# A change to a kernel

A Trainium2 kernel in Tile. Each change is traced through the code before it is run; then its result is given, and at the end why.

## The inputs

From the reference program:

~~~python
kernel_name = 'mk_seq_preln_d2_jaxref_r4_c1d18b'
~~~

The reference program's inputs, by name, type and shape:

~~~text
L0_attn_x: float32 [4, 1024, 256]
L0_attn_w_attn: float32 [256, 768]
L0_attn_b_attn: float32 [768]
L0_attn_w_proj: float32 [256, 256]
L0_attn_b_proj: float32 [256]
L0_ffn_router_w: float32 [256, 4]
L0_ffn_router_b: float32 [4]
L0_ffn_wq: float32 [4, 256, 256]
L0_ffn_bq: float32 [4, 256]
L0_ffn_wk: float32 [4, 256, 256]
L0_ffn_bk: float32 [4, 256]
L0_ffn_wv: float32 [4, 256, 256]
L0_ffn_bv: float32 [4, 256]
L0_ffn_wo: float32 [4, 256, 256]
L0_ffn_bo: float32 [4, 256]
L1_attn_Wq: float32 [256, 256]
L1_attn_Wk: float32 [256, 256]
L1_attn_Wv: float32 [256, 256]
L1_attn_Wo: float32 [256, 256]
L1_ffn_gate_w: float32 [256, 64]
L1_ffn_shared_gate_w: float32 [256, 1]
L1_ffn_shared_gate_up_w: float32 [256, 1024]
L1_ffn_shared_down_w: float32 [512, 256]
L1_ffn_expert_gate_up_w: float32 [64, 256, 256]
L1_ffn_expert_down_w: float32 [64, 128, 256]
~~~

## The kernel

This version passes the check below. Parts that the changes do not touch are left out, as marked.

~~~python
from contextlib import ExitStack
import numpy as np
import concourse.bass as bass
import concourse.tile as tile
from concourse import mybir
from concourse.masks import make_identity
from concourse._compat import with_exitstack
F32 = mybir.dt.float32
BF16 = mybir.dt.bfloat16
U32 = mybir.dt.uint32
I32 = mybir.dt.int32
AF = mybir.ActivationFunctionType
ALU = mybir.AluOpType
AX = mybir.AxisListType
PSUM = bass.MemoryType.PSUM
DRAM = bass.MemoryType.DRAM
P = 128
B, T, C = 4, 1024, 256
H, HD = 16, 16
VW = HD + 1
NG = 4
NT = T // P
NTOK = B * T
# ... lines 24 to 26 left out
EPS = 1e-5
NEG = -1.0e12
ROW_BIAS = 16
ROW_MAX = 17
GAP = 4
XW = C + E1
NROW = NTOK + CAP
def interleave(a, b):
    streams = [s for s in (a, b) if s is not None]
    while streams:
        for s in list(streams):
            try:
                next(s)
            except StopIteration:
                streams.remove(s)
class Kernel:
    def __init__(self, ctx, tc, ins, out):
        self.tc, self.nc, self.ins, self.out = tc, tc.nc, ins, out
        nc = self.nc
        self.const = ctx.enter_context(tc.tile_pool(name="const", bufs=1))
        self.xpool = ctx.enter_context(tc.tile_pool(name="x", bufs=1))
        self.npool = ctx.enter_context(tc.tile_pool(name="xnT", bufs=2))
        self.small = ctx.enter_context(tc.tile_pool(name="small", bufs=2))
        self.lnp = ctx.enter_context(tc.tile_pool(name="ln", bufs=3))
        self.x = []
        self.xnT_of = {}
        for b in range(B):
            t = self.xpool.tile([P, NT, C], F32, tag=f"x{b}", name=f"x{b}")
            queue = nc.scalar if b else nc.sync
            queue.dma_start(out=t, in_=ins["x"][b].rearrange("(i p) c -> p i c", p=P))
            self.x.append(t)
        self.ident = self.const.tile([P, P], F32, tag="ident", name="ident")
        make_identity(nc, self.ident)
        self.ones = self.const.tile([1, P], F32, tag="ones", name="ones")
        nc.gpsimd.memset(self.ones, 1.0)
    def layernorm(self, b, ps, rows=None, pool=None):
        for _ in self.norm(b, ps, rows, pool):
            pass
        return self.xnT_of[b]
    def norm(self, b, ps, rows=None, pool=None):
        nc = self.nc
        x = self.x[b]
        mv = self.small.tile([P, NT, 2], F32, tag="mv", name="mv")
        for i in range(NT):
            st = self.small.tile([P, 6], F32, tag="st", name="st")
            nc.vector.bn_stats(st, x[:, i, :])
            nc.vector.bn_aggr(mv[:, i, :], st)
        rstd = self.small.tile([P, NT], F32, tag="rstd", name="rstd")
        nc.vector.tensor_scalar(rstd, mv[:, :, 1], EPS, None, ALU.add)
        nc.scalar.activation(rstd, rstd, AF.Sqrt)
        nc.vector.reciprocal(rstd, rstd)
        shift = self.small.tile([P, NT], F32, tag="shift", name="shift")
        nc.vector.scalar_tensor_tensor(shift, mv[:, :, 0], -1.0, rstd, ALU.mult, ALU.mult)
        xnT = (pool or self.npool).tile([P, 2, T], F32, tag="xnT", name="xnT")
        for h in range(2):
            pt = ps.tile([P, 2, 4, P], F32, tag="s", name="pt")
            for q in range(4):
                i = 4 * h + q
                if rows is None:
                    xn = self.lnp.tile([P, C], F32, tag="xn", name="xn")
                else:
                    xn = rows[:, i, 0:C]
                nc.gpsimd.tensor_scalar(
                    xn, x[:, i, :], rstd[:, i : i + 1], shift[:, i : i + 1], ALU.mult, ALU.add
                )
                for c in range(2):
                    nc.tensor.transpose(pt[:, c, q, :], xn[:, c * P : (c + 1) * P], self.ident)
            nc.scalar.copy(
                xnT[:, :, h * 512 : (h + 1) * 512], pt.rearrange("p c q t -> p c (q t)")
# ... lines 96 to 99 left out
    def open_attention(self, ctx):
        tc, nc = self.tc, self.nc
        self.ps = ctx.enter_context(tc.tile_pool(name="ps", bufs=2, space=PSUM))
        self.ps_m = ctx.enter_context(tc.tile_pool(name="ps_m", bufs=3, space=PSUM))
        self.ps_av = ctx.enter_context(tc.tile_pool(name="ps_av", bufs=1, space=PSUM))
        self.qk = ctx.enter_context(tc.tile_pool(name="qk", bufs=3))
        self.pp = ctx.enter_context(tc.tile_pool(name="pp", bufs=6))
        self.p2 = ctx.enter_context(tc.tile_pool(name="p2", bufs=2))
        held = ctx.enter_context(tc.tile_pool(name="held", bufs=1))
        self.v_buf, self.mx_buf = [], []
        for k in range(2):
            v = held.tile([P, NT, H * VW + 32 - VW], F32, tag=f"v{k}", name=f"v{k}")
            nc.gpsimd.memset(v, 1.0)
            self.v_buf.append(v)
            m = held.tile([P, 4, 4, 32], F32, tag=f"mx{k}", name=f"mx{k}")
            nc.vector.memset(m, 0.0)
            self.mx_buf.append(m)
        self.n_v = self.n_mx = 0
        self.ident_b = held.tile([P, P], BF16, tag="ident_b", name="ident_b")
        nc.vector.tensor_copy(self.ident_b, self.ident)
        self.mask_qk = held.tile([P, P], BF16, tag="mask_qk", name="mask_qk")
        self.mask_kq = held.tile([P, P], BF16, tag="mask_kq", name="mask_kq")
        for m, step in ((self.mask_qk, -1), (self.mask_kq, 1)):
            nc.gpsimd.memset(m, 0.0)
            nc.gpsimd.affine_select(
                m, m, pattern=[[step, P]], compare_op=ALU.is_ge, fill=NEG, base=0,
                channel_multiplier=-step,
            )
    def next_v(self):
        self.n_v += 1
        return self.v_buf[self.n_v % 2]
    def project(self, w, g, xnT, name, n=NT):
        nc = self.nc
        pt = self.ps.tile([P, 2, 512], F32, tag="s", name=name)
        for h in range((n + 3) // 4):
            wd = min(512, n * P - h * 512)
            for c in range(2):
                nc.tensor.matmul(
                    pt[:, h, 0:wd],
                    lhsT=w[:, c, g * P : (g + 1) * P],
# ... lines 140 to 142 left out
                )
        return pt.rearrange("p h t -> p (h t)")[:, 0 : n * P]
    def project_v(self, w, xnT, v, n=NT):
        nc = self.nc
        for h in range((n + 3) // 4):
            m = min(4, n - 4 * h)
            pt = self.ps.tile([P, 4, C], F32, tag="s", name="pv")
            for q in range(m):
                i = 4 * h + q
                for c in range(2):
                    nc.tensor.matmul(
                        pt[:, q, :],
                        lhsT=xnT[:, c, i * P : (i + 1) * P],
# ... lines 156 to 164 left out
    def out_bias(self, pool, tag, bv, bo, wo):
        nc = self.nc
        col = self.p2.tile([P, 2], F32, tag="bcol", name="bcol")
        nc.sync.dma_start(out=col, in_=bv.rearrange("o (c p) -> p (o c)", p=P))
        rep = self.p2.tile([P, 2, P], F32, tag="brep", name="brep", bufs=1)
        nc.vector.tensor_copy(rep, col.unsqueeze(2).to_broadcast([P, 2, P]))
        row = self.p2.tile([P, C], F32, tag="brow", name="brow", bufs=1)
        nc.sync.dma_start(out=row, in_=bo.to_broadcast([P, C]))
        pb = self.ps_m.tile([P, 512], F32, tag="t", name="pbias")
        for c in range(2):
            nc.tensor.matmul(
                pb[:, 0:C], lhsT=rep[:, c, :], rhs=wo[:, c, :], start=(c == 0), stop=(c == 1)
            )
        out = pool.tile([P, C], F32, tag=tag, name="bias")
        nc.vector.tensor_tensor(out, pb[:, 0:C], row, ALU.add)
        return out
    def add_bias(self, b, bias):
        x = self.x[b]
        self.nc.gpsimd.tensor_tensor(x, x, bias.unsqueeze(1).to_broadcast([P, NT, C]), ALU.add)
    def units_of(self, job, causal):
        n = job["n"]
        first = n if n <= 4 else (n + 1) // 2
        halves = [(0, first * P)] + ([(first * P, (n - first) * P)] if n > first else [])
        units = []
        for g in range(NG):
            for k, (at, w) in enumerate(halves):
                nq = w // P
                u = dict(job=job, g=g, k=k, q0=at, nq=nq, es={}, last=k == len(halves) - 1)
                parts = halves[: k + 1] if causal else halves
                u["n_half"] = len(parts)
                u["max"] = [
                    (q, half, pair) for q in range(nq) for half in range(len(parts)) for pair in range(2)
                ]
                u["halves"] = parts
                u["n_kt"] = (at + w) // P if causal else n
                u["exp"] = [(kt, pair) for kt in range(u["n_kt"]) for pair in (1, 0)]
                units.append(u)
        return units
    def both(self, a, b, causal):
        nc = self.nc
        masks, after = [], []
        if a is not None:
            u, (q, half, pair) = a
            qa, ka = u["qk"]
            q0 = u["q0"] + q * P
            k0, w = u["halves"][half]
            diag = causal and half == u["k"]
            if diag:
                w = q0 + P - k0
            s = self.ps.tile([P, 2, 512], F32, tag="s", name="s1")
            for jj in range(2):
                r = 32 * (2 * pair + jj)
                nc.tensor.matmul(
                    s[:, jj, 0:w],
                    lhsT=qa[r : r + 32, q0 : q0 + P],
                    rhs=ka[r : r + 32, k0 : k0 + w],
                    start=True,
                    stop=not diag,
                )
                if diag:
                    masks.append((s[:, jj, w - P : w], self.mask_qk))
            mx = u["mx"][:, q, 2 * pair : 2 * pair + 2, half]
            after.append(
                lambda s=s, w=w: nc.vector.tensor_reduce(mx, s[:, :, 0:w], AX.X, ALU.max)
            )
        if b is not None:
            u, (kt, pair) = b
            qa, ka = u["qk"]
            diag = causal and kt * P >= u["q0"]
            q0 = kt * P - u["q0"] if diag else 0
            end = u["nq"] * P
            e = self.pp.tile([P, 2, 512], F32, tag="e", name="e")
            u["es"].setdefault(kt, {})[pair] = e, q0
            for jj in range(2):
                r = 32 * (2 * pair + jj)
                t = self.ps_m.tile([P, 512], F32, tag="t", name="s2")
                nc.tensor.matmul(
                    t[:, 0 : end - q0],
                    lhsT=ka[r : r + 32, kt * P : (kt + 1) * P],
                    rhs=qa[r : r + 32, u["q0"] + q0 : u["q0"] + end],
                    start=True,
                    stop=not diag,
                )
                if diag:
                    masks.append((t[:, 0:P], self.mask_kq))
                after.append(
                    lambda e=e, t=t, jj=jj: nc.scalar.activation(
                        e[:, jj, 0 : end - q0], t[:, 0 : end - q0], AF.Exp
                    )
                )
        for at, mask in masks:
            nc.tensor.matmul(at, lhsT=self.ident_b, rhs=mask, start=False, stop=True)
        for f in after:
            f()
    def set_max(self, u):
        nc = self.nc
        nq = u["nq"]
        self.n_mx += 1
        m = self.mx_buf[self.n_mx % 2]
        nc.vector.tensor_reduce(
            m[:, 0:nq, :, ROW_MAX], u["mx"][:, 0:nq, :, 0 : u["n_half"]], AX.X, ALU.max, negate=True
        )
        yield
        yield
        pm = self.ps_m.tile([P, 512], F32, tag="t", name="pm")
        for q in range(nq):
            nc.tensor.transpose(
                pm[:, q * P : (q + 1) * P], m[:, q].rearrange("p h r -> p (h r)"), self.ident
            )
        part = u["qk"][0][:, u["q0"] : u["q0"] + nq * P]
        nc.vector.tensor_tensor(part, pm[:, 0 : nq * P], part, ALU.add)
        yield
    def times_v(self, u, kt, half):
        nc = self.nc
        if kt == 0 and half == 0:
            u["av"] = self.ps_av.tile([P, 512], F32, tag="av", name="av")
        pairs = u["es"][kt] if half == 0 else u["es"].pop(kt)
        v = u["job"]["v"]
        end = u["nq"] * P
        for j in range(4):
            e, q0 = pairs[j // 2]
            mid = q0 + (end - q0 + P) // (2 * P) * P
            c0, c1 = (q0, mid) if half == 0 else (mid, end)
            if c0 == c1:
                continue
            c = (4 * u["g"] + j) * VW
            nc.tensor.matmul(
                u["av"][32 * j : 32 * j + 32, c0:c1],
                lhsT=v[:, kt, c : c + 32],
                rhs=e[:, j % 2, c0 - q0 : c1 - q0],
                start=(kt == 0 and half == 0),
                stop=(kt == u["n_kt"] - 1),
                skip_group_check=True,
            )
    def divide(self, u):
        nc = self.nc
        g, nq, i0 = u["g"], u["nq"], u["q0"] // P
        avs = self.p2.tile([P, 512], F32, tag="avs", name="avs")
        nc.scalar.copy(avs[:, 0 : nq * P], u["av"][:, 0 : nq * P])
        yield
        pt = self.ps_m.tile([P, 4, 4, 32], F32, tag="t", name="py")
        for q in range(nq):
            nc.tensor.transpose(
                pt[:, q].rearrange("p h r -> p (h r)"), avs[:, q * P : (q + 1) * P], self.ident
            )
        rec = self.p2.tile([P, 4, 4], F32, tag="rec", name="rec")
        nc.vector.reciprocal(rec[:, 0:nq], pt[:, 0:nq, :, HD])
        nc.vector.tensor_tensor(
            u["job"]["y"][:, i0 : i0 + nq, 64 * g : 64 * (g + 1)].rearrange(
                "p q (h d) -> p q h d", d=HD
            ),
            pt[:, 0:nq, :, 0:HD],
            rec[:, 0:nq].unsqueeze(3).to_broadcast([P, nq, 4, HD]),
            ALU.mult,
        )
        yield
    def project_out(self, y, wo, give, n=NT):
        nc = self.nc
        yield
        for h in range((n + 3) // 4):
            m = min(4, n - 4 * h)
            pt = self.ps.tile([P, 4, 2, P], F32, tag="s", name="pyT")
            for q in range(m):
                for c in range(2):
                    nc.tensor.transpose(
                        pt[:, q, c, :], y[:, 4 * h + q, c * P : (c + 1) * P], self.ident
                    )
            yT = self.pp.tile([P, 4, 2, P], F32, tag="e", name="yT")
            nc.scalar.copy(yT[:, 0:m], pt[:, 0:m])
            yield
            po = self.ps.tile([P, 4, C], F32, tag="s", name="po")
            for q in range(m):
                for c in range(2):
                    nc.tensor.matmul(
                        po[:, q, :], lhsT=yT[:, q, c, :], rhs=wo[:, c, :],
                        start=(c == 0), stop=(c == 1),
# ... lines 341 to 343 left out
    def add_to_x(self, b):
        def give(i, m, po):
            xs = self.x[b][:, i : i + m, :]
            self.nc.vector.tensor_tensor(xs, po, xs, ALU.add)
        return give
    def run_attention(self, jobs, causal):
        with self.tc.manual_schedule(engines={mybir.EngineType.PE}):
            self._run_attention(jobs, causal)
    def _run_attention(self, jobs, causal):
        units = [u for job in jobs for u in self.units_of(job, causal)]
        ahead, behind, starts = [], [], {}
        for u in units:
            u["first"] = len(ahead)
            ahead += [(u, s, k == len(u["max"]) - 1) for k, s in enumerate(u["max"])]
            behind += [(u, s, k == len(u["exp"]) - 1) for k, s in enumerate(u["exp"])]
        unit = max(len(u["max"]) for u in units)
        lead = unit + min(GAP, unit)
        if len(units) == NG * len(jobs):
            lead = min(lead, 2 * unit - 1)
        running = []
        def begin(name, u, parts, now=False):
            if now:
                next(parts)
            running.append(parts)
            u[name] = parts
        def settle(parts):
            for _ in parts:
                pass
            if parts in running:
                running.remove(parts)
        def prepare(u):
            yield from u["job"]["prepare"](u["job"])
        def divide(u):
            parts = self.divide(u)
            next(parts)
            yield
            if "y" not in u["job"]:
                if ended:
                    settle(ended[-1])
                u["job"]["y"] = self.p2.tile([P, NT, C], F32, tag="y", name="y", bufs=1)
            yield from parts
        def make_qk(u):
            yield from u["job"]["make_qk"](u["job"], u["g"])
        def values(u):
            yield from u["job"]["values"](u["job"])
        def finish(u):
            for o in units:
                if o["job"] is u["job"]:
                    settle(o["divide"])
            yield from u["job"]["finish"](u["job"])
        held = []
        ended, divides = [], []
        before = 0
        for u in units:
            if u["k"]:
                continue
            if u["g"] == 0:
                at = max(u["first"] - 24, before)
                before = u["first"]
                starts.setdefault(at, []).append(("prepare", u, prepare))
            at = max(0, u["first"] - 6)
            if held[2:]:
                at = max(at, min(u["first"], held[-3] + lead))
            starts.setdefault(at, []).append(("make", u, make_qk))
            held.append(u["first"] + sum(len(o["max"]) for o in units if o["job"] is u["job"] and o["g"] == u["g"]))
        late = []
        for tick in range(len(ahead) + lead + 4):
            for name, u, f in starts.pop(tick, ()):
                begin(name, u, f(u))
            a = ahead[tick] if tick < len(ahead) else None
            b = behind[tick - lead] if 0 <= tick - lead < len(behind) else None
            if a is not None and "mx" not in a[0]:
                u = a[0]
                if u["k"] == 0:
                    if u["g"] == 0:
                        settle(u["prepare"])
                        begin("valued", u["job"], values(u))
                    settle(u["make"])
                u["qk"] = u["job"]["qk", u["g"]]
                u["mx"] = self.p2.tile([P, 4, 4, 2], F32, tag="mx", name="mx")
            if b is not None and b[1][0] == 0:
                settle(b[0]["set_max"])
            self.both(a and a[:2], b and b[:2], causal)
            if a is not None and a[2]:
                begin("set_max", a[0], self.set_max(a[0]), True)
            while late and late[0][0] <= tick:
                _, u, kt, half = late.pop(0)
                if (u["g"], u["k"], kt, half) == (0, 0, 0, 0):
                    settle(u["job"]["valued"])
                self.times_v(u, kt, half)
                if kt == u["n_kt"] - 1 and half == 1:
                    if divides[1:]:
                        settle(divides[-2])
                    begin("divide", u, divide(u), True)
                    divides.append(u["divide"])
                    if u["g"] == NG - 1 and u["last"]:
                        begin("finish", u, finish(u))
                        ended.append(u["finish"])
            if b is not None and len(b[0]["es"][b[1][0]]) == 2:
                late += [(tick + 2 + h, b[0], b[1][0], h) for h in range(2)]
            for _ in range((len(running) + 3) // 4):
                parts = running.pop(0)
                if next(parts, self) is not self:
                    running.append(parts)
        assert not late
        while running:
            settle(running[0])
    def load_w(self, pool, name, src, width):
        t = pool.tile([P, 2, width], F32, tag=name, name=name)
        self.nc.sync.dma_start(out=t, in_=src.rearrange("(c p) n -> p c n", p=P))
        return t
    def load_row(self, pool, name, src):
        t = pool.tile([1, C], F32, tag=name, name=name)
        self.nc.sync.dma_start(out=t, in_=src)
        return t
    def layer0_attn(self):
        tc, nc, ins = self.tc, self.nc, self.ins
# ... lines 461 to 465 left out
        bq = rp.tile([P, NG], F32, tag="a_bq", name="bq")
        bk = rp.tile([P, NG], F32, tag="a_bk", name="bk")
# ... lines 468 to 471 left out
        kc = self.p2.tile([P, T], F32, tag="kc", name="kc")
# ... lines 473 to 475 left out
        for b in range(B):
            def prepare(job, b=b):
                yield from self.norm(b, self.ps)
                job["xnT"] = self.xnT_of[b]
                self.add_bias(b, bias)
            def values(job):
                job["v"] = self.next_v()
                yield from self.project_v(wv, job["xnT"], job["v"])
            def make_qk(job, g):
                qa = self.qk.tile([P, T], F32, tag="qa", name="qa")
                ka = self.qk.tile([P, T], F32, tag="ka", name="ka")
# ... lines 487 to 493 left out
                nc.vector.scalar_tensor_tensor(
                    ka, pk, bk[:, g : g + 1], kc, ALU.add, ALU.add
                )
                yield
            def finish(job, b=b):
                yield from self.project_out(job["y"], wo, self.add_to_x(b))
                yield from self.route0(b)
            jobs.append(dict(n=NT, prepare=prepare, make_qk=make_qk, values=values, finish=finish))
        self.run_attention(jobs, causal=True)
    def open_ffn(self, ctx):
        tc = self.tc
        self.r1 = ctx.enter_context(tc.tile_pool(name="r1", bufs=1))
        self.rows = ctx.enter_context(tc.tile_pool(name="rows", bufs=2))
        self.w1 = ctx.enter_context(tc.tile_pool(name="w1", bufs=2))
        dram = ctx.enter_context(tc.tile_pool(name="d1", bufs=1, space=DRAM))
        self.xc = [dram.tile([E0 * T, C], F32, tag=f"xc{b}", name=f"xc{b}") for b in range(B)]
        self.routed = {}
    def ffn_constants(self):
        nc, ins, rp = self.nc, self.ins, self.r1
        self.rw = rp.tile([P, 2, E0], F32, tag="rw", name="rw")
        nc.sync.dma_start(out=self.rw, in_=ins["r_w"].rearrange("(c p) e -> p c e", p=P))
        self.rb = rp.tile([1, E0], F32, tag="rb", name="rb")
        nc.sync.dma_start(out=self.rb, in_=ins["r_b"])
        self.f_bq = rp.tile([P, E0, NG], F32, tag="bq", name="bq")
        self.f_bk = rp.tile([P, E0, NG], F32, tag="bk", name="bk")
# ... lines 519 to 521 left out
        self.n_of = rp.tile([1, B, E0], F32, tag="n_of", name="n_of")
        zeros = rp.tile([P, C], F32, tag="zeros", name="zeros")
        nc.gpsimd.memset(zeros, 0.0)
        for b in range(B):
            nc.sync.dma_start(
                out=self.xc[b].rearrange("(i p) c -> p i c", p=P),
                in_=zeros.unsqueeze(1).to_broadcast([P, E0 * NT, C]),
            )
        self.before = rp.tile([P, P], F32, tag="before", name="before")
        nc.gpsimd.memset(self.before, 1.0)
        nc.gpsimd.affine_select(
            self.before, self.before, pattern=[[1, P]], compare_op=ALU.is_gt, fill=0.0, base=0,
            channel_multiplier=-1,
        )
        self.allones = rp.tile([P, P], F32, tag="allones", name="allones")
        nc.gpsimd.memset(self.allones, 1.0)
        self.place = rp.tile([P, T], F32, tag="place", name="place")
        nc.gpsimd.iota(
            self.place, pattern=[[1, T]], base=0, channel_multiplier=0,
            allow_small_or_imprecise_dtypes=True,
        )
        self.base = rp.tile([P, E0], F32, tag="base", name="base")
        nc.gpsimd.iota(
            self.base, pattern=[[T, E0]], base=0, channel_multiplier=0,
            allow_small_or_imprecise_dtypes=True,
        )
        self.tiles = rp.tile([1, NT], F32, tag="tiles", name="tiles")
        nc.gpsimd.iota(
            self.tiles, pattern=[[P, NT]], base=0, channel_multiplier=0,
            allow_small_or_imprecise_dtypes=True,
        )
        self.neg = rp.tile([P, 1], F32, tag="neg", name="neg")
        nc.sync.dma_start(out=self.neg, in_=ins["neg_rows"])
    def route0(self, b):
        nc, rp, sm = self.nc, self.r1, self.small
        rows = self.rows.tile([P, NT, C], F32, tag="rows", name="rows")
# ... lines 558 to 560 left out
        pl = self.ps_m.tile([P, 512], F32, tag="t", name="pl")
        lg = pl[:, 0 : NT * E0].rearrange("p (i e) -> p i e", e=E0)
        for i in range(NT):
            for c in range(2):
                nc.tensor.matmul(
                    lg[:, i, :], lhsT=xnT[:, c, i * P : (i + 1) * P], rhs=self.rw[:, c, :],
                    start=(c == 0), stop=False,
                )
            nc.tensor.matmul(lg[:, i, :], lhsT=self.ones, rhs=self.rb, start=False, stop=True)
        pr = sm.tile([P, NT, E0], F32, tag="pr", name="pr")
        self.softmax(pr, lg, E0)
        rank = sm.tile([P, NT, E0], F32, tag="rank", name="rank")
        nc.vector.memset(rank, 0.0)
        cmp = sm.tile([P, NT], F32, tag="cmp", name="cmp")
        for e in range(E0):
            for o in range(E0):
                if o == e:
                    continue
                nc.vector.tensor_tensor(
                    cmp, pr[:, :, o], pr[:, :, e], ALU.is_ge if o < e else ALU.is_gt
                )
                nc.vector.tensor_tensor(rank[:, :, e], rank[:, :, e], cmp, ALU.add)
        mem = sm.tile([P, NT, E0], F32, tag="mem", name="mem")
        nc.vector.tensor_scalar(mem, rank, 1.5, None, ALU.is_lt)
        counts = sm.tile([P, NT + 1, E0], F32, tag="counts", name="counts")
        nc.gpsimd.memset(counts[:, 0, :], 0.0)
        for i in range(NT):
            nc.gpsimd.tensor_tensor(counts[:, i + 1, :], counts[:, i, :], mem[:, i, :], ALU.add)
        yield
        yield
        pc = self.ps_m.tile([P, 512], F32, tag="t", name="pc")
        nb = NT * E0
        nc.tensor.matmul(
            pc[:, 0:nb], lhsT=self.before, rhs=mem.rearrange("p i e -> p (i e)"),
            start=True, stop=False,
        )
        nc.tensor.matmul(
            pc[:, 0:nb], lhsT=self.allones, rhs=counts[:, 0:NT, :].rearrange("p i e -> p (i e)"),
            start=False, stop=True,
        )
        nc.tensor.matmul(
            pc[:, nb : nb + E0], lhsT=self.allones, rhs=counts[:, NT, :], start=True, stop=True
        )
        cnt = rp.tile([P, E0], F32, tag=f"cnt{b}", name="cnt")
        nc.vector.tensor_copy(cnt, pc[:, nb : nb + E0])
        more = sm.tile([1, E0, NT], F32, tag="more", name="more")
        nc.vector.tensor_tensor(
            more, cnt[0:1, :].unsqueeze(2).to_broadcast([1, E0, NT]),
            self.tiles.unsqueeze(1).to_broadcast([1, E0, NT]), ALU.is_gt,
        )
        nc.vector.tensor_reduce(self.n_of[:, b, :], more, AX.X, ALU.add)
        at = sm.tile([P, NT, E0], F32, tag="at", name="at")
        nc.vector.tensor_tensor(
            at, pc[:, 0:nb].rearrange("p (i e) -> p i e", e=E0),
            self.base.unsqueeze(1).to_broadcast([P, NT, E0]), ALU.add,
        )
        dest = rp.tile([P, NT, 2], U32, tag=f"dest{b}", name="dest")
        wt = rp.tile([P, NT, 2], F32, tag=f"wt{b}", name="wt")
        df = sm.tile([P, NT, 2], F32, tag="df", name="df")
        for k in range(2):
            for out, val in ((df, at), (wt, pr)):
                t = sm.tile([P, NT, E0], F32, tag="of_k", name="of_k")
                nc.vector.scalar_tensor_tensor(t, rank, float(k), val, ALU.is_equal, ALU.mult)
                nc.vector.tensor_reduce(out[:, :, k], t, AX.X, ALU.add)
        nc.vector.tensor_copy(dest, df)
        for i in range(NT):
# ... lines 627 to 634 left out
    def softmax(self, out, logits, n):
        nc = self.nc
        m = self.small.tile([P, NT], F32, tag="sm_m", name="sm_m")
        nc.vector.tensor_reduce(m, logits, AX.X, ALU.max)
        nc.vector.tensor_tensor(out, logits, m.unsqueeze(2).to_broadcast([P, NT, n]), ALU.subtract)
        nc.scalar.activation(out, out, AF.Exp)
        nc.vector.tensor_reduce(m, out, AX.X, ALU.add)
        nc.vector.reciprocal(m, m)
        nc.vector.tensor_tensor(out, out, m.unsqueeze(2).to_broadcast([P, NT, n]), ALU.mult)
    def layer0_ffn(self):
        tc, nc, ins = self.tc, self.nc, self.ins
        nf = self.small.tile([1, E0], F32, tag="nf", name="nmax")
        nc.vector.tensor_reduce(nf, self.n_of.rearrange("o b e -> o e b"), AX.X, ALU.max)
        n_tiles = self.r1.tile([1, E0], I32, tag="n", name="n")
        nc.vector.tensor_copy(n_tiles, nf)
        def load(e):
            wp = self.w1
            return dict(
                q=self.load_w(wp, "wq", ins["f_wq"][e], 512),
                k=self.load_w(wp, "wk", ins["f_wk"][e], 512),
                v=self.load_w(wp, "wv", ins["f_wv"][e], C),
                o=self.load_w(wp, "wo", ins["f_wo"][e], C),
            )
# ... lines 658 to 672 left out
    def expert0(self, b, e, n, w, bias):
        nc = self.nc
        cnt = self.routed[b]["cnt"]
        def prepare(job):
            rows = self.rows.tile([P, NT, C], F32, tag="rows", name="xr")
# ... lines 678 to 681 left out
            kc = self.p2.tile([P, T], F32, tag="kc", name="kc")
# ... lines 683 to 688 left out
            xT = self.npool.tile([P, 2, T], F32, tag="xnT", name="xT")
            for h in range((n + 3) // 4):
                m = min(4, n - 4 * h)
                pt = self.ps.tile([P, 2, 4, P], F32, tag="s", name="pt")
# ... lines 693 to 703 left out
        def values(job):
            job["v"] = self.next_v()
            yield from self.project_v(w["v"], job["xnT"], job["v"], n)
        def make_qk(job, g):
            qa = self.qk.tile([P, T], F32, tag="qa", name="qa")
            ka = self.qk.tile([P, T], F32, tag="ka", name="ka")
# ... lines 710 to 721 left out
        def give(i, m, po):
            os = self.pp.tile([P, 4, C], F32, tag="e", name="os")
            nc.vector.tensor_tensor(
                os[:, 0:m], po, bias.unsqueeze(1).to_broadcast([P, m, C]), ALU.add
            )
            r0 = e * T + i * P
            nc.gpsimd.dma_start(
                out=self.xc[b][r0 : r0 + m * P, :].rearrange("(i p) c -> p i c", p=P), in_=os[:, 0:m]
            )
# ... lines 731 to 734 left out
    def combine0(self, b):
        nc, r = self.nc, self.routed[b]
        for i in range(NT):
            for k in range(2):
                g = self.lnp.tile([P, C], F32, tag="xn", name="g")
# ... lines 740 to 747 left out
    def layer1_attn(self):
        tc, nc, ins = self.tc, self.nc, self.ins
        with tc.tile_pool(name="w2", bufs=1) as wp:
# ... lines 751 to 756 left out
            cos = wp.tile([P, T], F32, tag="cos", name="cos")
            sin = wp.tile([P, T], F32, tag="sin", name="sin")
            one = wp.tile([P, 1], F32, tag="one", name="one")
# ... lines 760 to 763 left out
            for b in range(B):
                def prepare(job, b=b):
                    yield from self.norm(b, self.ps)
                    job["xnT"] = self.xnT_of[b]
                def values(job):
                    job["v"] = self.next_v()
                    yield from self.project_v(wv, job["xnT"], job["v"])
                def make_qk(job, g):
                    xnT = job["xnT"]
                    qa = self.qk.tile([P, T], F32, tag="qa", name="qa")
                    ka = self.qk.tile([P, T], F32, tag="ka", name="ka")
                    job["qk", g] = qa, ka
                    for a, w, ws in ((qa, wq, wqs), (ka, wk, wks)):
                        t = self.p2.tile([P, T], F32, tag="kc", name="rot")
# ... lines 778 to 794 left out
    def layer1_ffn(self):
        tc, nc, ins, out = self.tc, self.nc, self.ins, self.out
        with ExitStack() as ctx:
            ps = ctx.enter_context(tc.tile_pool(name="ps3", bufs=2, space=PSUM))
            psb = ctx.enter_context(tc.tile_pool(name="ps3b", bufs=1, space=PSUM))
            wp = ctx.enter_context(tc.tile_pool(name="w3", bufs=1))
            ep = ctx.enter_context(tc.tile_pool(name="e3", bufs=4))
            p2 = ctx.enter_context(tc.tile_pool(name="p3", bufs=2))
            p4 = ctx.enter_context(tc.tile_pool(name="p4", bufs=4))
            rp = ctx.enter_context(tc.tile_pool(name="r3", bufs=1))
            xp = ctx.enter_context(tc.tile_pool(name="xnT3", bufs=B))
            dp = ctx.enter_context(tc.tile_pool(name="d3", bufs=1, space=DRAM))
            xd = dp.tile([NROW, XW], F32, tag="xd", name="xd")
# ... lines 808 to 810 left out
            sdw = wp.tile([P, IS // P, C], F32, tag="sdw", name="sdw")
            nc.sync.dma_start(out=sdw, in_=ins["sd_w"].rearrange("(f p) c -> p f c", p=P))
            before = wp.tile([P, P], F32, tag="before", name="before")
# ... lines 814 to 818 left out
            allones = wp.tile([P, P], F32, tag="allones", name="allones")
            nc.gpsimd.memset(allones, 1.0)
            slots = wp.tile([P, P], F32, tag="slots", name="slots")
# ... lines 822 to 825 left out
            parts = wp.tile([P, NTOK // P, 3], BF16, tag="parts", name="parts")
# ... lines 827 to 835 left out
            comb = wp.tile([3, 2], F32, tag="comb", name="comb")
            nc.sync.dma_start(out=comb, in_=ins["comb"])
            spare = wp.tile([P, 1], F32, tag="spare", name="spare")
# ... lines 839 to 842 left out
            nspare = wp.tile([P, 1], F32, tag="nspare", name="nspare")
            nc.vector.tensor_scalar(nspare, spare, -1.0, None, ALU.mult)
            zeros = wp.tile([P, XW], F32, tag="zeros", name="zeros")
# ... lines 846 to 849 left out
            def load(e):
                gu = ep.tile([P, 2, 2 * I1], F32, tag="gu", name="gu")
                nc.sync.dma_start(out=gu, in_=ins["e_gu"][e].rearrange("(c p) f -> p c f", p=P))
                dn = ep.tile([P, C], F32, tag="dn", name="dn")
                nc.sync.dma_start(out=dn, in_=ins["e_dn"][e])
                weights[e] = gu, dn
            slot_of, xnTs = [], []
            count = rp.tile([P, E1], F32, tag="count0", name="count0")
            nc.vector.memset(count, 0.0)
            psg = psb.tile([P, 512], F32, tag="psg", name="psg")
            for b in range(B):
                rows = p2.tile([P, NT, XW], F32, tag="rows", name="rows")
                xnT = self.layernorm(b, ps, rows, xp)
                xnTs.append(xnT)
                pl = ps.tile([P, NT, E1], F32, tag="a", name="pl3")
# ... lines 865 to 876 left out
                pr = p2.tile([P, NT, E1], F32, tag="pr", name="pr3")
                self.softmax(pr, pl, E1)
                mem = p2.tile([P, NT, E1], F32, tag="mem", name="mem3")
                v8 = p2.tile([P, NT, TOPK], F32, tag="v8", name="v8")
# ... lines 881 to 884 left out
                total = self.small.tile([P, NT], F32, tag="total", name="total")
# ... lines 886 to 894 left out
                counts = p2.tile([P, NT, E1], F32, tag="counts", name="counts")
                for i in range(NT):
                    nc.gpsimd.tensor_copy(counts[:, i, :], count)
                    after = rp.tile([P, E1], F32, tag=f"count{(i + 1) % 2}", name="count")
                    nc.gpsimd.tensor_tensor(after, count, mem[:, i, :], ALU.add)
                    count = after
                pc = ps.tile([P, NT, E1], F32, tag="a", name="pc")
# ... lines 902 to 904 left out
                so = rp.tile([P, NT, E1], F32, tag=f"so{b}", name="so")
                nc.vector.scalar_tensor_tensor(so, pc, 1.0, mem, ALU.add, ALU.mult)
                slot_of.append(so)
            sig = wp.tile([P, NTOK // P], F32, tag="sig", name="sig")
            nc.scalar.activation(sig, psg[:, 0 : NTOK // P], AF.Sigmoid)
            def shared():
                for b in range(B):
                    for h in range(2):
                        xs = xnTs[b][:, :, h * 512 : (h + 1) * 512]
                        act = p2.tile([P, IS // P, 512], F32, tag="act", name="act")
                        for f in range(IS // P):
                            pgu = ps.tile([P, 2, 512], F32, tag="s", name="pgu")
# ... lines 917 to 925 left out
                            sl = p2.tile([P, 512], F32, tag="sl", name="sl")
# ... lines 927 to 929 left out
                        po = ps.tile([P, 4, C], F32, tag="s", name="po3")
                        os = p2.tile([P, 4, C], F32, tag="os", name="os")
# ... lines 932 to 949 left out
            def find(quad):
                pi = ps.tile([P, 512], F32, tag="a", name="pi")
                for k in range(NTOK // P):
                    b, i = divmod(k, NT)
                    hot = p4.tile([P, 4, P], BF16, tag="hot", name="hot")
# ... lines 955 to 966 left out
                found = p2.tile([3, 512], F32, tag="found", name="found")
                nc.scalar.copy(found, pi[0:3, :])
                pn = ps.tile([P, 512], F32, tag="a", name="pn")
# ... lines 970 to 974 left out
                num = p2.tile([P, 4, 2], F32, tag="num", name="num")
                nc.vector.tensor_copy(num, pn[:, 0:8].rearrange("p (e n) -> p e n", n=2))
                nf = p2.tile([P, 4], F32, tag="nf", name="nf")
# ... lines 978 to 980 left out
                idx = p2.tile([P, 4], U32, tag="idx", name="idx")
# ... lines 982 to 986 left out
            def experts(quad):
                for k in range(4):
# ... lines 989 to 991 left out
                    xg = p4.tile([P, XW], F32, tag="xg", name="xg")
# ... lines 993 to 996 left out
                    pt = ps.tile([P, 2, P], F32, tag="a", name="pt3")
                    for c in range(2):
                        nc.tensor.transpose(pt[:, c, :], xg[:, c * P : (c + 1) * P], self.ident)
                    xT = p2.tile([P, 2, P], F32, tag="xT", name="xT")
                    nc.scalar.copy(xT, pt)
                    ph = ps.tile([P, 2, P], F32, tag="a", name="ph")
# ... lines 1003 to 1008 left out
                    sl = p2.tile([P, P], F32, tag="sle", name="sle")
                    nc.scalar.activation(sl, ph[:, 0, :], AF.Silu)
                    ac = p2.tile([P, P], F32, tag="ace", name="ace")
                    nc.vector.tensor_tensor(ac, sl, ph[:, 1, :], ALU.mult)
                    po = ps.tile([P, C], F32, tag="a", name="poe")
                    nc.tensor.matmul(po, lhsT=ac, rhs=dn, start=True, stop=True)
                    ye = p4.tile([P, C], F32, tag="ye", name="ye")
# ... lines 1016 to 1025 left out
def tile_kernel(ctx, tc, ins, out):
    k = Kernel(ctx, tc, ins, out)
    with ExitStack() as att:
        k.open_attention(att)
        with ExitStack() as ffn:
            k.open_ffn(ffn)
            k.layer0_attn()
            k.layer0_ffn()
        k.layer1_attn()
    k.layer1_ffn()
def _strips(w):
    w = np.asarray(w)
    out = np.zeros((*w.shape[:-1], H, 32), w.dtype)
    out[..., :HD] = w.reshape(*w.shape[:-1], H, HD)
    return out.reshape(*w.shape[:-1], H * 32)
def _by_row(v, bias_row=None, max_row=0.0):
    v = v.reshape(H, 32).copy()
    if bias_row is not None:
        v[:, ROW_BIAS] = bias_row
    v[:, ROW_MAX] = max_row
    return np.ascontiguousarray(v.reshape(NG, P).T)
def _swapped(w):
    return w.reshape(w.shape[0], -1, 2)[:, :, ::-1].reshape(w.shape)
# ... lines 1049 to 1054 left out
    half = HD // 2
# ... lines 1056 to 1094 left out
def build(arrays):
    import concourse.bacc as bacc
    nc = bacc.Bacc("TRN2", target_bir_lowering=False, num_devices=1)
    ins = {
        k: nc.dram_tensor(f"in_{k}", a.shape, mybir.dt.from_np(a.dtype), kind="ExternalInput").ap()
        for k, a in arrays.items()
    }
    out = nc.dram_tensor("out_rows", (NROW, C), F32, kind="ExternalOutput").ap()
    with tile.TileContext(nc) as tc:
        tile_kernel(tc, ins, out)
    return nc
def kernel(**inputs):
    from concourse.bass_utils import run_bass_kernel_spmd as _run
    arrays = _layout(inputs)
    nc = build(arrays)
    r = _run(nc, [{f"in_{k}": a for k, a in arrays.items()}], core_ids=[0])
    return r.results[0]["out_rows"][:NTOK].reshape(B, T, C)
~~~

## The check

Each version is built for the chip and then run in the instruction-level simulator with its race detector on. The run must end, and the outputs must be finite and agree with the reference within bounds. A version can fail by a data race, a semaphore race, a deadlock, NaN or inf, wrong values, a read of memory that it has not written, or a refusal by the build. The simulator fills memory that was never written with NaN and refuses most reads of bytes that still belong to an earlier tile. Tile gives a tile its slot at its first write; tiles of one tag take their slots in the order in which the code first writes them, while other ready work may be reordered; a deadlock over slots is found when the kernel is built. The race detector takes semaphore waits and drains, with what follows from them, as order. Queue order serves between TensorE's matmuls and transposes, except in the row-tile case below; on another engine it does not order a compute instruction's write after an earlier compute instruction's read, whatever the distance. It also counts as data races, when nothing orders them, two engines on one PSUM bank and 32-partition quadrant, reads included; two matmuls from different row tiles of one tiling mode into one bank and quadrant; and two Pool instructions in which different Q7 cores both read or both write the same 16 partitions, the cores being counted from each operand's start partition. A wait on an engine's compute instruction covers its earlier compute instructions. Most reads of SBUF or PSUM bytes last written under another tensor's name are refused, padding included.

## Change 1, to the kernel above

~~~diff
--- before.py
+++ after.py
@@ -117,14 +117,18 @@
         self.n_v = self.n_mx = 0
         self.ident_b = held.tile([P, P], BF16, tag="ident_b", name="ident_b")
         nc.vector.tensor_copy(self.ident_b, self.ident)
-        self.mask_qk = held.tile([P, P], BF16, tag="mask_qk", name="mask_qk")
         self.mask_kq = held.tile([P, P], BF16, tag="mask_kq", name="mask_kq")
-        for m, step in ((self.mask_qk, -1), (self.mask_kq, 1)):
-            nc.gpsimd.memset(m, 0.0)
-            nc.gpsimd.affine_select(
-                m, m, pattern=[[step, P]], compare_op=ALU.is_ge, fill=NEG, base=0,
-                channel_multiplier=-step,
-            )
+        nc.gpsimd.memset(self.mask_kq, 0.0)
+        nc.gpsimd.affine_select(
+            self.mask_kq, self.mask_kq, pattern=[[1, P]], compare_op=ALU.is_ge, fill=NEG, base=0,
+            channel_multiplier=-1,
+        )
+        self.mask = held.tile([P, P], F32, tag="mask", name="mask")
+        nc.gpsimd.memset(self.mask, 0.0)
+        nc.gpsimd.affine_select(
+            self.mask, self.mask, pattern=[[-1, P]], compare_op=ALU.is_ge, fill=NEG, base=0,
+            channel_multiplier=1,
+        )
     def next_v(self):
         self.n_v += 1
         return self.v_buf[self.n_v % 2]
@@ -196,10 +200,28 @@
                     (q, half, pair) for q in range(nq) for half in range(len(parts)) for pair in range(2)
                 ]
                 u["halves"] = parts
-                u["n_kt"] = (at + w) // P if causal else n
-                u["exp"] = [(kt, pair) for kt in range(u["n_kt"]) for pair in (1, 0)]
+                n_kt = (at + w) // P if causal else n
+                u["kts"] = [n_kt - 1, n_kt - 2, *range(n_kt - 2)] if causal else list(range(n_kt))
+                u["exp"] = [(kt, pair) for kt in u["kts"] for pair in (1, 0)]
                 units.append(u)
         return units
+    def max_width(self, u, step, causal):
+        q, half, _ = step
+        k0, w = u["halves"][half]
+        return u["q0"] + (q + 1) * P - k0 if causal and half == u["k"] else w
+    def exp_from(self, u, kt, causal):
+        return max(0, kt * P - u["q0"]) if causal else 0
+    def next_max(self, u, b, causal):
+        left = u["left"]
+        if b is None:
+            return left.pop(0)
+        o, (kt, pair) = b
+        width = o["nq"] * P - self.exp_from(o, kt, causal)
+        best = min(
+            left, key=lambda s: (s[2] == pair, abs(self.max_width(u, s, causal) - width))
+        )
+        left.remove(best)
+        return best
     def both(self, a, b, causal):
         nc = self.nc
         masks, after = [], []
@@ -207,10 +229,8 @@
             u, (q, half, pair) = a
             qa, ka = u["qk"]
             q0 = u["q0"] + q * P
-            k0, w = u["halves"][half]
-            diag = causal and half == u["k"]
-            if diag:
-                w = q0 + P - k0
+            k0 = u["halves"][half][0]
+            w = self.max_width(u, (q, half, pair), causal)
             s = self.ps.tile([P, 2, 512], F32, tag="s", name="s1")
             for jj in range(2):
                 r = 32 * (2 * pair + jj)
@@ -219,19 +239,22 @@
                     lhsT=qa[r : r + 32, q0 : q0 + P],
                     rhs=ka[r : r + 32, k0 : k0 + w],
                     start=True,
-                    stop=not diag,
-                )
+                    stop=True,
+                )
+            mx = u["mx"][:, q, 2 * pair : 2 * pair + 2, half]
+            def maxima(s=s, w=w, diag=causal and half == u["k"]):
                 if diag:
-                    masks.append((s[:, jj, w - P : w], self.mask_qk))
-            mx = u["mx"][:, q, 2 * pair : 2 * pair + 2, half]
-            after.append(
-                lambda s=s, w=w: nc.vector.tensor_reduce(mx, s[:, :, 0:w], AX.X, ALU.max)
-            )
+                    d = s[:, :, w - P : w]
+                    nc.vector.tensor_tensor(
+                        d, d, self.mask.unsqueeze(1).to_broadcast([P, 2, P]), ALU.add
+                    )
+                nc.vector.tensor_reduce(mx, s[:, :, 0:w], AX.X, ALU.max)
+            after.append(maxima)
         if b is not None:
             u, (kt, pair) = b
             qa, ka = u["qk"]
+            q0 = self.exp_from(u, kt, causal)
             diag = causal and kt * P >= u["q0"]
-            q0 = kt * P - u["q0"] if diag else 0
             end = u["nq"] * P
             e = self.pp.tile([P, 2, 512], F32, tag="e", name="e")
             u["es"].setdefault(kt, {})[pair] = e, q0
@@ -243,17 +266,21 @@
                     lhsT=ka[r : r + 32, kt * P : (kt + 1) * P],
                     rhs=qa[r : r + 32, u["q0"] + q0 : u["q0"] + end],
                     start=True,
-                    stop=not diag,
+                    stop=True,
                 )
                 if diag:
-                    masks.append((t[:, 0:P], self.mask_kq))
+                    masks.append(t)
                 after.append(
                     lambda e=e, t=t, jj=jj: nc.scalar.activation(
                         e[:, jj, 0 : end - q0], t[:, 0 : end - q0], AF.Exp
                     )
                 )
-        for at, mask in masks:
-            nc.tensor.matmul(at, lhsT=self.ident_b, rhs=mask, start=False, stop=True)
+        for t in masks:
+            for j in range(0, P, 32):
+                nc.tensor.matmul(
+                    t[j : j + 32, 0:P], lhsT=self.ident_b[:, j : j + 32], rhs=self.mask_kq,
+                    start=False, stop=True, skip_group_check=True,
+                )
         for f in after:
             f()
     def set_max(self, u):
@@ -276,14 +303,15 @@
         yield
     def times_v(self, u, kt, half):
         nc = self.nc
-        if kt == 0 and half == 0:
+        first = kt == u["kts"][0]
+        if first and half == 0:
             u["av"] = self.ps_av.tile([P, 512], F32, tag="av", name="av")
         pairs = u["es"][kt] if half == 0 else u["es"].pop(kt)
         v = u["job"]["v"]
         end = u["nq"] * P
         for j in range(4):
             e, q0 = pairs[j // 2]
-            mid = q0 + (end - q0 + P) // (2 * P) * P
+            mid = end if end - q0 <= 2 * P else (q0 + end) // 2
             c0, c1 = (q0, mid) if half == 0 else (mid, end)
             if c0 == c1:
                 continue
@@ -292,8 +320,8 @@
                 u["av"][32 * j : 32 * j + 32, c0:c1],
                 lhsT=v[:, kt, c : c + 32],
                 rhs=e[:, j % 2, c0 - q0 : c1 - q0],
-                start=(kt == 0 and half == 0),
-                stop=(kt == u["n_kt"] - 1),
+                start=(first and half == 0),
+                stop=(kt == u["kts"][-1]),
                 skip_group_check=True,
             )
     def divide(self, u):
@@ -354,12 +382,13 @@
         ahead, behind, starts = [], [], {}
         for u in units:
             u["first"] = len(ahead)
-            ahead += [(u, s, k == len(u["max"]) - 1) for k, s in enumerate(u["max"])]
-            behind += [(u, s, k == len(u["exp"]) - 1) for k, s in enumerate(u["exp"])]
+            u["left"] = list(u["max"])
+            ahead += [u] * len(u["max"])
+            behind += [(u, s) for s in u["exp"]]
         unit = max(len(u["max"]) for u in units)
         lead = unit + min(GAP, unit)
         if len(units) == NG * len(jobs):
-            lead = min(lead, 2 * unit - 1)
+            lead = min(lead, 2 * unit - 2)
         running = []
         def begin(name, u, parts, now=False):
             if now:
@@ -410,10 +439,9 @@
         for tick in range(len(ahead) + lead + 4):
             for name, u, f in starts.pop(tick, ()):
                 begin(name, u, f(u))
-            a = ahead[tick] if tick < len(ahead) else None
+            u = ahead[tick] if tick < len(ahead) else None
             b = behind[tick - lead] if 0 <= tick - lead < len(behind) else None
-            if a is not None and "mx" not in a[0]:
-                u = a[0]
+            if u is not None and "mx" not in u:
                 if u["k"] == 0:
                     if u["g"] == 0:
                         settle(u["prepare"])
@@ -421,17 +449,17 @@
                     settle(u["make"])
                 u["qk"] = u["job"]["qk", u["g"]]
                 u["mx"] = self.p2.tile([P, 4, 4, 2], F32, tag="mx", name="mx")
-            if b is not None and b[1][0] == 0:
+            if b is not None and b[1] == b[0]["exp"][0]:
                 settle(b[0]["set_max"])
-            self.both(a and a[:2], b and b[:2], causal)
-            if a is not None and a[2]:
-                begin("set_max", a[0], self.set_max(a[0]), True)
+            self.both(u and (u, self.next_max(u, b, causal)), b, causal)
+            if u is not None and not u["left"]:
+                begin("set_max", u, self.set_max(u), True)
             while late and late[0][0] <= tick:
                 _, u, kt, half = late.pop(0)
-                if (u["g"], u["k"], kt, half) == (0, 0, 0, 0):
+                if (u["g"], u["k"], kt, half) == (0, 0, u["kts"][0], 0):
                     settle(u["job"]["valued"])
                 self.times_v(u, kt, half)
-                if kt == u["n_kt"] - 1 and half == 1:
+                if kt == u["kts"][-1] and half == 1:
                     if divides[1:]:
                         settle(divides[-2])
                     begin("divide", u, divide(u), True)
~~~

### Trace

1. The hunks, in order.
- `open_attention`: drops `mask_qk`; keeps BF16 `mask_kq`; adds F32 `mask` [P, P] in `held`.
- `units_of`: `n_kt` becomes the list `kts`, causal order `[n_kt - 1, n_kt - 2, *range(n_kt - 2)]`; adds helpers `max_width`, `exp_from`, `next_max`.
- `both`, part a: the matmul into `s` (tag "s", two banks) gets `stop=True`; the mask is added by VectorE into `s`.
- `both`, part b: `q0` from `exp_from`; `stop=True` on `t` (tag "t"); four mask matmuls of 32 partitions each.
- `times_v`: `first` from `kts[0]`; new `mid`; new start and stop flags on `av`.
- `_run_attention`: `ahead` holds units; `lead` cap `2 * unit - 2`; triggers use `kts[0]`, `kts[-1]`, `exp[0]`.

2. Masks. `self.mask` has the same pattern (`[[-1, P]]`, multiplier 1) as the old `mask_qk`, and is written by memset and `affine_select` before use. In `maxima`, `tensor_tensor(d, d, mask...)` has one PSUM input and a 4-byte PSUM write, which is legal. The reduce follows on the same tile, outside any critical section, and Tile adds that wait. All columns `0:w` were written by the two matmuls. Closed.

3. `max_width` and `exp_from`. With `half == k`, `k0 = u["q0"]`, so the width is `(q + 1) * 128`, the old `q0 + P - k0`. `max(0, kt*P - q0)` equals the old `q0` on both branches. `next_max` removes each step of `left` once, and `ahead` holds `len(max)` ticks for each unit, so every `mx` cell is written before `set_max` begins on `not u["left"]`.

4. Mask matmuls on `t`. The score matmul (`start=True`) writes `t[:, 0 : end - q0]`, at least 128 columns on all 128 partitions, so bits are set on columns 0:128. The four matmuls write `t[j : j + 32, 0:P]` for j = 0, 32, 64, 96 with `start=False` and add. The Trainium skill, "PSUM — Partial Sum Buffer", states that the last-matmul flag has no observable effect and the bits stay set until the next `first_mm`, so `stop=True` earlier does not change the bits. Each has K = 128 rows from partition 0, so the four differ in column tile and quadrant, not in row tile. The same 128×32 shape occurs in `times_v`. The score matmul is 32-row by 128-column, a different tiling mode, so queue order serves. No race.

5. Units, causal, n = 8. `halves = [(0, 512), (512, 512)]`. Unit k=0: `nq = 4`, `n_kt = 4`, `kts = [3, 2, 0, 1]`. Unit k=1: `q0 = 512`, `n_kt = 8`, `kts = [7, 6, 0, 1, 2, 3, 4, 5]`. `end = 512` in both.

6. `times_v`, unit k=0, columns of `av` on quadrant j. The question: does the first matmul, covering only part of the bank, leave columns with stale bits or unwritten data?
- kt=3, half 0: `q0 = 384`, `end - q0 = 128 <= 256`, `mid = 512`; writes 384:512 with `start=True`. This clears the bits of the whole bank on quadrant j. Half 1: `c0 == c1`, skipped.
- kt=2: `q0 = 256`, `mid = 512`; one matmul over 256:512, `start=False`. Columns 256:384 have clear bits and are overwritten; 384:512 add.
- kt=0: `q0 = 0`, `mid = 256`; half 0 overwrites 0:256; half 1 adds on 256:512.
- kt=1: `q0 = 128`, width 384, `mid = 320`; 128:320 and 320:512 add.
The same PSUM page states that a matmul without `first_mm` adds where the bit is set and overwrites where it is clear, element by element, which covers the mixed matmul of kt=2. Column 0:128 gets kt 0; 128:256 gets 0, 1; 256:384 gets 2, 0, 1; 384:512 gets all four. That is the causal sum, and every column is written before `divide` copies `0:512`.

7. Unit k=1. kt=7 starts on 384:512; kt=6 covers 256:512; kt=0 overwrites 0:256 and adds on 256:512; kt=1..3 add over 0:512; kt=4 has `q0 = 0`, diagonal; kt=5 has `q0 = 128`, `mid = 320`. The rhs slices `e[:, j % 2, c0 - q0 : c1 - q0]` reach at most `end - q0`, which the Exp wrote.

8. Order of `late`. kt A completes at tick T and queues T+2 and T+3; kt B completes at T+2 and queues T+4, T+5. The order is kept. A skipped half 1 still runs `u["es"].pop(kt)`. `divide` begins on `kts[-1]`, half 1. The next unit's first matmul comes one tick later, and the `avs` copy is already issued through `now=True`, so the single `ps_av` slot is released without a cycle on TensorE.

9. Non-causal jobs. `kts = range(n)`, `q0 = 0`, `start` on kt=0 half 0 as before. New `mid`: `end` = 128 or 256 gives one matmul; 384 gives 192 + 192; 512 gives 256 + 256. Half 1 of kt=0 overwrites on clear bits. The lines that choose n in `layer0_ffn` and the causal flag of `layer1_attn` are left out.

10. `lead` and `settle(b[0]["set_max"])`. Causal: 32 units against `NG * len(jobs) = 16`, no cap; `unit = 16`, `lead = 20`. `exp` lengths are 8 and 16, equal to `max` lengths, so b of a unit starts 20 ticks after its a, past its last max step at offset 15. The trigger `b[1] == exp[0]` fires once, on (3, 1) or (7, 1), before the first read of the updated `qa`. For single-half units (n ≤ 4), `unit = 2n` and the cap is `4n - 2`: n=1 gives `lead = min(4, 2) = 2` (was 3); `set_max` begins at the end of offset 1, and b starts at offset 2, so the key exists. n=2 gives 6 (was 7); n=3 gives 10 unchanged; n=4 gives 12. For n=1, `set_max` of the next unit begins at the end of offset 3, after the settle at 2, so the two `mx_buf` tiles do not overlap. Does `divide` still precede `finish`? It is begun just above, and `settle` completes it.

11. Slots. Tags "s", "t" and "e" get the same allocations per tick as before: one `s`, two `t`, one `e`. Reordering `kts` does not alter how long an `e` tile lives. Each is read by `times_v` within three ticks of its pair completing, so about five are live of six, as before. `s` is held for one more VectorE instruction, which depends only on matmuls issued earlier. SBUF grows by 512 − 256 = 256 bytes per partition; the total cannot be formed from the printed lines.

12. `valued`. The key is now `(0, 0, kts[0], 0)`, which is the first `times_v` call of the job, (kt=3, half 0), so `job["v"]` is complete before `v[:, kt, c : c + 32]` is read.

13. Weighing. No step found a certain fault. The riskiest new access is the kt=2 and kt=6 matmul over `av[..., 256:512]`, half on clear bits and half on set bits. It is closed by `start=(first and half == 0)`, which clears the whole bank on each quadrant, together with the per-column rule that the simulator follows. Next comes the four-way mask matmul issued after `stop=True`, carrying `skip_group_check=True`. The forecast is a pass, with residual risk in the simulator's handling of these two places and in the shorter `lead` for n ≤ 2.

Verdict before the run: it passes the check (chance of passing: 72 in 100).

### Result

The version passed the check. It also gave the right result on a Trainium2 chip.

## Why change 1 passed

A near version produced NaN or inf:

~~~text
NonfiniteError: dt.float32@s2_427_set:[[512, 128], [1, 128]]_acted has 3 nonfinite elements, 0.018310546875%
~~~

From that version to this one:

~~~diff
--- before.py
+++ after.py
@@ -116,4 +116,12 @@
             self.mx_buf.append(m)
         self.n_v = self.n_mx = 0
+        self.ident_b = held.tile([P, P], BF16, tag="ident_b", name="ident_b")
+        nc.vector.tensor_copy(self.ident_b, self.ident)
+        self.mask_kq = held.tile([P, P], BF16, tag="mask_kq", name="mask_kq")
+        nc.gpsimd.memset(self.mask_kq, 0.0)
+        nc.gpsimd.affine_select(
+            self.mask_kq, self.mask_kq, pattern=[[1, P]], compare_op=ALU.is_ge, fill=NEG, base=0,
+            channel_multiplier=-1,
+        )
         self.mask = held.tile([P, P], F32, tag="mask", name="mask")
         nc.gpsimd.memset(self.mask, 0.0)
@@ -217,5 +225,5 @@
     def both(self, a, b, causal):
         nc = self.nc
-        after = []
+        masks, after = [], []
         if a is not None:
             u, (q, half, pair) = a
@@ -247,4 +255,5 @@
             qa, ka = u["qk"]
             q0 = self.exp_from(u, kt, causal)
+            diag = causal and kt * P >= u["q0"]
             end = u["nq"] * P
             e = self.pp.tile([P, 2, 512], F32, tag="e", name="e")
@@ -260,4 +269,6 @@
                     stop=True,
                 )
+                if diag:
+                    masks.append(t)
                 after.append(
                     lambda e=e, t=t, jj=jj: nc.scalar.activation(
@@ -265,10 +276,9 @@
                     )
                 )
-            if causal and kt * P >= u["q0"]:
-                after.append(
-                    lambda e=e: nc.gpsimd.affine_select(
-                        e[:, :, 0:P], e[:, :, 0:P], pattern=[[0, 2], [1, P]],
-                        compare_op=ALU.is_ge, fill=0.0, base=0, channel_multiplier=-1,
-                    )
+        for t in masks:
+            for j in range(0, P, 32):
+                nc.tensor.matmul(
+                    t[j : j + 32, 0:P], lhsT=self.ident_b[:, j : j + 32], rhs=self.mask_kq,
+                    start=False, stop=True, skip_group_check=True,
                 )
         for f in after:
~~~

The most fragile place is the diagonal tile of `t` in `both`. `maxima` adds `self.mask` before reducing, so the maximum that `set_max` folds into `qa` covers only allowed keys. A later key can exceed that maximum by enough to overflow Exp.

The loop `for t in masks:` prevents this. It adds `self.mask_kq` (fill `NEG`) to `t[j : j + 32, 0:P]` before `for f in after` issues the Exp, so those entries give 0. The kernel before the change likewise added `mask_kq` ahead of Exp. The add holds because the `start=True` score matmul wrote columns 0:128: the Trainium skill, "PSUM — Partial Sum Buffer", states that a matmul without `first_mm` accumulates where the bit is set, and that `last_mm` changes nothing.

The near version ran Exp on raw scores and zeroed `e[:, :, 0:P]` afterwards with `affine_select`. Its message names the activated output of `s2_427_set`, 128 by 128: 3 of 16384 elements is 0.0183%. Width 128 means `end - q0 = 128`, so in a causal job with n = 8, kt=3 or kt=7, a tile that is wholly diagonal; the differing lines act only on causal jobs. The message does not place the three elements, but `mask_kq` adds 0 at allowed positions, so the two versions differ before Exp only at masked positions, and the three lie there.

The deciding rule comes from the message: a nonfinite Exp result fails even if it is overwritten later. On a chip `fill=0.0` would likely have replaced them (not run).

The trace in hindsight. Steps 4 and 6 decided it: the four mask matmuls add onto set bits, and `start=(first and half == 0)` clears the `av` bank, so columns 256:384 are overwritten at kt=2. Step 4 showed that the mask adds but did not ask why it must come before Exp, which is the risk the near version exposes; step 13 ranked `av` above it. Step 9 and the single-half cases of step 10 rested on left-out lines that choose n; step 11 could not form the SBUF total. The result settles the simulator doubts of step 13 and the space. Its simulated run covers the shorter `lead` only if these inputs give n ≤ 2.

To carry over. When a change moves or rewrites a causal mask in a softmax whose maximum is taken over allowed keys only, check that the mask reaches the scores before Exp, since a masked score can exceed that maximum and overflow. If the mask is added by a matmul with `start=False`, confirm that an earlier matmul wrote the same columns and quadrants.
